# A change to a kernel

A Trainium2 kernel in raw Bass. Each change is traced through the code before it is run; then its result is given, and at the end why.

## The inputs

From the reference program:

~~~python
kernel_name = 'mk_prb_d1_jaxref_r8_0222c1'
~~~

The reference program's inputs, by name, type and shape:

~~~text
L0_attn_q_input: float32 [4, 512, 256]
L0_attn_Wq: float32 [256, 256]
L0_attn_bq: float32 [256]
L0_attn_Wk: float32 [16, 256]
L0_attn_bk: float32 [16]
L0_attn_Wv: float32 [16, 256]
L0_attn_bv: float32 [16]
L0_attn_Wo: float32 [256, 256]
L0_attn_bo: float32 [256]
L0_ffn_w_router: float32 [256, 32]
L0_ffn_corr_bias: float32 [32]
L0_ffn_gate_w: float32 [32, 256, 176]
L0_ffn_up_w: float32 [32, 256, 176]
L0_ffn_down_w: float32 [32, 176, 256]
L0_ffn_sh_gate_w: float32 [256, 352]
L0_ffn_sh_up_w: float32 [256, 352]
L0_ffn_sh_down_w: float32 [352, 256]
~~~

## The kernel

This version passes the check below. Parts that the changes do not touch are left out, as marked.

~~~python
from contextlib import ExitStack
import numpy as np
import concourse.bass as bass
from concourse import mybir
F32 = mybir.dt.float32
BF16 = mybir.dt.bfloat16
F16 = mybir.dt.float16
U32 = mybir.dt.uint32
I32 = mybir.dt.int32
ALU = mybir.AluOpType
ACT = mybir.ActivationFunctionType
AX = mybir.AxisListType.X
P = 128
B, T, D = 4, 512, 256
# ... lines 15 to 33 left out
NSLOT = ((NTOK * TOPK) // SR + E - 1 + SUB - 1) // SUB
# ... lines 35 to 49 left out
NST = 4
# ... lines 51 to 58 left out
EARLY_ROUTING, EARLY_CLEARS = 10, 18
CLEARED = (NSLOT + NPAD - 1) // NPAD
# ... lines 61 to 69 left out
VRQ = 99
# ... lines 71 to 73 left out
class Once:
    def __init__(self, eng):
        self.eng, self.top = eng, {}
    def wait_ge(self, sem, value):
        if value > self.top.get(id(sem), 0):
            self.top[id(sem)] = value
            self.eng.wait_ge(sem, value)
class Chain:
    def __init__(self, sem):
        self.sem, self.n = sem, 0
    def mark(self, ins):
        ins.then_inc(self.sem, 1)
# ... lines 86 to 90 left out
        self.used, self.last_of = {}, [None] * 8
        self.count = [0] * 9
        self.before = {}
# ... lines 94 to 98 left out
        self.before[key] = [u for u in dict.fromkeys(self.last_of[k] for k in banks) if u]
        speaker = banks[0] if speaker is None else speaker
        self.count[speaker] += 1
        self.used[key] = (speaker, self.count[speaker])
# ... lines 103 to 105 left out
def merged(a, b):
    out, j = [], 0
    for i, f in enumerate(a):
# ... lines 109 to 118 left out
def max_steps(b):
    if b == 0:
        return [("maxu", b, i, h0, nh, 2) for i, nh in enumerate((4, 2, 1, 1)) for h0 in range(0, NH, nh * 2)]
    return [("maxu", b, i, h0, nh, 1) for g in range(NG) for i, nh in enumerate((4, 2, 1, 1))
# ... lines 123 to 136 left out
def attend_steps(units, streams):
    out, late, due = [], None, []
    for b, groups in units:
        place, done, fill = 0, [0] * len(streams[b]), streams[b]
        def filler():
            nonlocal place
            place += 1
            for n, (p0, p1, steps) in enumerate(fill):
# ... lines 145 to 147 left out
        for g in groups:
            for j in range(IT):
                for half in range(2 if T - j * P > 256 else 1):
                    out.append(("S", b, g, j, half))
                    if half == 0:
# ... lines 153 to 156 left out
                if late is not None:
                    out.append(("PV", *late))
# ... lines 159 to 164 left out
            if b + 2 < B:
                out.append(("stack", b + 2, g))
        assert done == [len(s) for _, _, s in fill], (b, done)
    return out + [("PV", *late)] + [s for d in due for s in d] + [("heads", *late[:2])]
def slots_of(j):
    return range(RS * j, RS * (j + 1))
def round_of(j):
    a, b = 2 * j, 2 * j + 1
    gated = [("turn_gated", a), ("turn_gated", b)]
    if j == 0:
        return [("turn", 2), ("turn", 3)] + gated
    if j == ROUNDS - 1:
        return [("gate_up", a), ("down", j - 1), ("gate_up", b)] + [gated[0], ("late_scores", 0), gated[1],
                ("late_scores", 1), ("down", j)]
    return [("gate_up", a), ("gate_up", b), ("down", j - 1), ("turn", a + 2), ("turn", b + 2)] + gated
def make_plan():
    steps = [("stats", 0), ("stats", 1), ("norm", 0), ("rows_act", 0), ("stats", 2), ("norm", 1), ("rows_act", 1),
             ("stats", 3)]
    first = [(0, KC), (0, 0), (0, 1)]
    steps += [("proj1", *u) for u in first] + [("norm", 2), ("norm", 3), ("rows", 2), ("rows", 3), ("stats", 4), ("stats", 5)]
    steps += [("proj2", *u) for u in first] + [("gate", 0, 0), ("up", 0, 0), ("norm", 4), ("rows", 4), ("stats", 6)]
    steps += [("proj3", *u) for u in first] + [("stack", 0, 0), ("gate", 0, 1), ("up", 0, 1), ("norm", 5), ("rows", 5)]
    steps += [("stats", 7), ("norm", 6), ("rows", 6), ("norm", 7), ("rows", 7), ("gated", 0, 0), ("gated", 0, 1), ("masks",)]
    steps += [("gate", 0, 2), ("up", 0, 2), ("values", 0), ("gated", 0, 2)]
    steps += proj_steps((1, KC), (1, 0), (1, 1)) + [("values", 1), ("stack", 1, 0)]
    clears = [("clear", n) for n in range(CLEARED)]
    routing = [*[("groups", n) for n in range(3)], ("group_max",), *[("gtop", n) for n in range(4)], ("rmask",),
               *[("mtop", n) for n in range(4)], ("combine",), ("totals",), ("ranks",), ("offsets",), ("slot_experts",),
               *[("places", n) for n in range(6)]]
    steps += gate_steps(1)[:7]
    early = proj_steps((2, KC), (3, KC)) + [("values", 2), ("values", 3), ("sigmoid",)]
    later = gate_steps(1)[7:] + proj_steps((2, 0), (2, 1)) + gate_steps(2) + proj_steps((3, 0), (3, 1))
    others = early + merged(later, routing[:EARLY_ROUTING])
    steps += merged(merged(max_steps(0), others), clears[:EARLY_CLEARS])
# ... lines 199 to 210 stand in the diff
         (0, 48, sends[cuts[1]:cuts[2]]), (1, 31, load_steps(12, FIRST_LATE)),
         (39, 47, [*load_steps(FIRST_LATE, 23), ("load", 29), ("load", 30), ("load", 23)]),
         (40, 41, [("spread",)]), (44, 45, [("experts",)])],
        [(0, 2, [("down", B - 1, 2), ("down", B - 1, 3)]), (1, 8, [*[("down", b, i) for i in range(IT)], ("load", 27), ("load", 28)]),
         (4, 5, [("first_rows",)])],
    ]
    steps += attend_steps([(0, range(NG)), (1, range(NG)), (2, range(NG))], streams)
    ends = [("load", 24), ("down", B - 1, 0), ("attT", b, 0), ("down", B - 1, 1), ("attT", b, 1),
            *load_steps(25, 27)]
    steps += merged(ends, sends[cuts[2]:]) + attend_steps([(B - 1, range(LATE_GROUPS, NG))], streams)
    steps += [("load", 31), ("sa", 0), ("sa", 1), *[("sb", i) for i in range(RS)]]
    tail = attend_steps([(B - 1, range(LATE_GROUPS))], {B - 1: []}) + [("attT", B - 1, 0), ("attT", B - 1, 1)]
    plan = Plan()
    scores = maxes = firsts = 0
    def oldest():
        return min(SINGLES, key=lambda k: plan.taken[k])
    def place(kind, *a):
        nonlocal scores, maxes, firsts
        plan.add(kind, *a)
        if kind == "norm":
            for t in (2 * a[0], 2 * a[0] + 1):
                plan.bank(("norm", t), t % (4 if t < 8 else 2))
        elif kind in ("proj1", "values", "gate", "up"):
            plan.bank(("proj" if kind == "proj1" else kind, *a), 4 + firsts % 4)
            firsts += 1
        elif kind == "maxu" and a[0] == 0:
            plan.bank(("maxu", *a), 2 * (maxes % 2), 2 * (maxes % 2) + 1)
            maxes += 1
        elif kind == "sa":
            plan.bank((kind, *a), a[0] % 2)
        elif kind == "sb":
            plan.bank((kind, *a), (2, 3, 0, 1)[a[0]])
        elif kind in ("maxu", "down", "attT", "totals", "ranks", "experts"):
            plan.bank((kind, *a), oldest())
        elif kind in ("mrows", "heads"):
            plan.bank((kind, *a), oldest())
        elif kind == "S":
            plan.bank(("S", *a), 2 * (scores % 2), 2 * (scores % 2) + 1)
            scores += 1
        elif kind == "PV" and a[2] == 0:
# ... lines 251 to 273 left out
def build(nc, x, first, proj, tables, shared, sdn, wts, out):
    plan = make_plan()
    nth, used, before = plan.nth, plan.used, plan.before
    with ExitStack() as ctx:
        def sb(name, shape, dt=F32):
            return ctx.enter_context(nc.sbuf_tensor(name, shape, dt))
        def sbv(name, shape, dt=F32):
            return sb(name, shape, dt)[tuple(slice(None) for _ in shape)]
        def sem(name):
            return ctx.enter_context(nc.semaphore(name))
        def sems(name, n):
            return [sem(f"{name}{i}") for i in range(n)]
# ... lines 286 to 317 left out
        mask_sb = sbv("mask_sb", [P, 5, P], BF16)
        sdn_sb = sb("sdn_sb", [P, len(SH), D])
        posu = sbv("posu", [P, NT, 8], U32)
        stage = sbv("stage", [P, NST, ROW])
# ... lines 322 to 380 left out
        for g in range(NG):
            dies.append((start + g * ST_GROUP * T // 2, start + (g + 1) * ST_GROUP * T // 2, ("S", 2, g, IT - 1, 0)))
# ... lines 383 to 392 left out
        for g in range(LATE_GROUPS, NG):
            dies.append((start + g * ST_GROUP * T // 2, start + (g + 1) * ST_GROUP * T // 2, ("S", B - 1, g, IT - 1, 0)))
# ... lines 395 to 417 left out
        index = mx.rearrange("p a b c -> p (a b c)")[:, 0:NIX * RS].bitcast(U32).rearrange("p (a b) -> p a b", a=NIX)
        weight = slot_view(NIX * RS * (E + 1)).rearrange("p (a b c) -> p a b c", a=NIX, b=RS)
        assert slot_at[0] <= KC * NTOK
        rows_of_two = [(c, D * i) for c in range(KC) for i in range(IT)]
        ys = [attT[:, c, at:at + D] for c, at in rows_of_two[:NY]]
        second_gu = [attT[:, :, 2 * T:2 * T + 2 * M], sgu_flat[:, 0:GU].rearrange("p (a b) -> p a b", a=KC)]
        first_rest = [v[i * SR:i * SR + MR, 0:D] for v in (bo_sb, first_k.bitcast(F32)) for i in range(2)]
        second_dn = [sgu_flat[:, GU:GU + D], sgu_flat[:, GU + D:GU + 2 * D], attT[:, 1, 2 * D:3 * D], attT[:, 1, 3 * D:4 * D]]
        second_rest = [last_hidden[i * SR:i * SR + MR, 2, c * D:(c + 1) * D] for c in range(2) for i in range(2)]
        bank = ctx.enter_context(nc.psum_tensor("bank", [P, 8, 512], F32))
        rows_d = nc.dram_tensor("rows_d", [NTOK, ROW], F32).ap()
        q_d = nc.dram_tensor("q_d", [B, 3, D, T], BF16).ap()
        k_d = nc.dram_tensor("k_d", [B, 3, HD, T], BF16).ap()
        m_d = nc.dram_tensor("m_d", [3, NH * T], BF16).ap()
        xg_d = nc.dram_tensor("xg_d", [CLEARED * NPAD * P, ROW], F32).ap()
        acc_d = [nc.dram_tensor(f"acc_d{i}", [SUB * FULL, D], F32).ap() for i in range(2)]
        x_v = x.rearrange("(t p) d -> p t d", p=P)
        filled, emptied = sems("filled", 8), sems("emptied", 9)
        x_in = sems("x_in", len(X_CUTS))
        first_in, proj_in, tables_in, shared_in, sdn_in = [
            sem(n) for n in ("first_in", "proj_in", "tables_in", "shared_in", "sdn_in")]
        row_out, qk_out, max_in = sems("row_out", 4), sems("qk_out", NPB), sems("max_in", 2)
        stacked = [sems(f"stacked{b}_", NG) for b in range(B)]
        comb_out, init_in, cleared = sem("comb_out"), sem("init_in"), sem("cleared")
        loaded, stored, gathered, added = sem("loaded"), sems("stored", NOB), sems("gathered", 2), sems("added", NY)
        part_in = sems("part_in", 2 * PIECES)
        fetched, sent = sems("fetched", NST), sems("sent", NST)
        second_gu_done, second_dn_done, second_rest_done, first_done, weight_done, scaled_done = [
            sem(n) for n in ("second_gu_done", "second_dn_done", "second_rest_done", "first_done", "weight_done", "scaled_done")]
        merged_done, out_done, halves_done, max_kept, restored, ones_done = [
            sem(n) for n in ("merged_done", "out_done", "halves_done", "max_kept", "restored", "ones_done")]
        dve_step, act_step, pool_step = sem("dve_step"), sem("act_step"), sem("pool_step")
        pool_ready, dve_ready, mask_ready, bias_ready = sem("pool_ready"), sem("dve_ready"), sem("mask_ready"), sem("bias_ready")
        stats_done, rstd_done, norm_done, values_done = sem("stats_done"), sem("rstd_done"), sem("norm_done"), sem("values_done")
        high_done, mid_done = sem("high_done"), sem("mid_done")
# ... lines 453 to 458 stand in the diff
            sem(n) for n in ("ntile_done", "below_ready", "below_done", "ends_ready", "offs_ready")]
        slot_experts_done, spread_ready, places_ready, places_done, tokens_ready = [
            sem(n) for n in ("slot_experts_done", "spread_ready", "places_ready", "places_done", "tokens_ready")]
        pad_ready, sigmoid_done, silu_done = [sem(n) for n in ("pad_ready", "sigmoid_done", "silu_done")]
        proj_units = [s[1:] for s in plan.steps if s[0] == "proj1"]
        score_units = [s[1:] for s in plan.steps + plan.tail if s[0] == "S"]
        sub_by = {u: "dve" if u[0] == 0 or u[1] == KC else "pool" for u in proj_units}
        sub_nth = {u: sum(sub_by[v] == sub_by[u] for v in proj_units[:i + 1]) for i, u in enumerate(proj_units)}
        qk_nth = {u: i for i, u in enumerate(proj_units)}
        px_of = {u: i for i, u in enumerate(score_units)}
        grp = sfc[:, :, 0:E].rearrange("p t (g k) -> p t g k", k=GE)
        selb2 = selb.rearrange("p t e -> p (t e)")
        def heads_of(j, half):
            if T - j * P > 256:
                return (2 * half, 2 * half + 1), 1
# ... lines 474 to 479 stand in the diff
            return q_late[:, h // 2, h % 2 * T:(h % 2 + 1) * T] if is_late(b, h // ST_GROUP) else qs[b % 2][:, h, :]
        def keys_of(b, g):
            return k_late if is_late(b, g) else ks[b % 3]
        def sums_of(b, g):
            return o_rows[1 if is_late(b, g) else 2 * (b == B - 1)][:, g % 2, :]
        def acc_of(i):
            return i % 2 if i < NSLOT - LAST else 0
        def slot_before(i):
            return next((j for j in range(i - 1, -1, -1) if acc_of(j) == acc_of(i)), None)
        def rows_of(j):
            return xg_d[RS * j * P:RS * (j + 1) * P, :].rearrange("(s p) c -> p s c", p=P)
        def all_stored(w):
            for n in range(NOB):
                w.wait_ge(stored[n], 16 * ORES.count(n))
        def first_experts_dead(w):
            k, n = used["sb", RS * DEAD_FROM - 1]
            w.wait_ge(filled[k], n)
            w.wait_ge(second_gu_done, RS * DEAD_FROM)
            downs_done(w, DEAD_FROM - 1)
        def downs_done(w, j):
            for s in range(2):
                k, n = used["sd", j, s]
                w.wait_ge(filled[k], n)
        def piece(h):
            return slice(h * NT * D // PIECES, (h + 1) * NT * D // PIECES)
        def part_of(a, q):
            n = E * WCOL - (2 * SUB - SUB * a - q) * NT * D
            return weights[:, n:n + NT * D]
        def tokens_of(rows, h, n=1):
            b, t = TAIL_ORDER[h // 2], h % 2 * IT // 2
            return rows[b * T:(b + 1) * T, :].rearrange("(p t) d -> p (t d)", t=IT)[:, t * D:(t + n * IT // 2) * D]
        def load_parts(eng, w):
            downs_done(w, ROUNDS - 1)
            for a in (1, 0):
                last = max(i for i in range(NSLOT) if acc_of(i) == a)
                w.wait_ge(added[last % NY], 16 * (last // NY + 1))
# ... lines 516 to 519 left out
        def sync_program(eng):
            w = Once(eng)
            for n, (t0, t1) in enumerate(X_CUTS):
# ... lines 523 to 535 left out
            def stack(b, g):
# ... lines 537 to 540 left out
                if b >= 2:
                    heads = slice(g * ST_GROUP, (g + 1) * ST_GROUP)
                    k, n = used["S", b - 2, g, IT - 1, 0]
# ... lines 544 to 554 left out
            def fetch(t):
# ... lines 556 to 559 left out
                w.wait_ge(sent[t % NST], 16 * TOPK * (t // NST))
                eng.dma_start(stage[:, t % NST, :], rows_d[t * P:(t + 1) * P, :]).then_inc(fetched[t % NST], 16)
            def load(n):
                if n == 0:
# ... lines 564 to 567 left out
                    w.wait_ge(pv_done, nth["PV", 0, NG - 1, IT - 1])
# ... lines 569 to 584 left out
            def load_rows(j):
                if j == 1:
                    for n in range(NST):
                        w.wait_ge(sent[n], 16 * TOPK * NT // NST)
                    w.wait_ge(pv_done, nth["PV", B - 1, NG - 1, IT - 1])
# ... lines 590 to 638 left out
            eng.dma_start(q_late[96:VRQ, 0:EVEN, :], m_d.rearrange("j (e c) -> j e c", e=NH // 2)[:, 0:EVEN, :]).then_inc(restored, 16)
# ... lines 640 to 644 left out
        def scalar_program(eng):
# ... lines 646 to 700 left out
            def exps(b, g, j, half):
                k, n = used["S", b, g, j, half]
                u = px_of[b, g, j, half]
                wide = (T - j * P) * heads_of(j, half)[1]
# ... lines 705 to 707 left out
                if u >= NPX:
                    w.wait_ge(pv_done, nth[("PV", *score_units[u - NPX][:3])])
                w.wait_ge(filled[k], n)
                eng.activation(pexp_of(b, g, u)[:, :, 0:wide], bank[:, k:k + 2, 0:wide], ACT.Exp).then_inc(emptied[k], 1)
            def head_rows(b, g):
                at = b * NG + g - 2
                if b < B - 1 and at >= 0 or is_late(b, g) and g >= 2:
                    k2, n2 = used["heads", at // NG, at % NG]
                    w.wait_ge(filled[k2], n2)
                w.wait_ge(pv_done, nth["PV", b, g, IT - 1])
                eng.copy(sums_of(b, g), bank[:, O_BANK, :]).then_inc(emptied[HEADS_SUM], 1)
            def turned_heads(b, half):
                k, n = used["attT", b, half]
                w.wait_ge(filled[k], n)
                eng.copy(attT[:, :, b * T + half * 2 * P:b * T + (half + 1) * 2 * P].rearrange("p c (i t) -> p i c t", t=P),
# ... lines 723 to 783 left out
            def take(kind, *a):
# ... lines 785 to 797 left out
                elif kind == "masks":
                    w.wait_ge(tables_in, 16)
                    eng.copy(mask_sb, masks32).then_inc(mask_ready, 1)
# ... lines 801 to 806 left out
                elif kind == "first_rows":
                    for n in range(NST):
                        w.wait_ge(sent[n], 16 * TOPK * NT // NST)
                    eng.dma_start(xg[0][:, 0:2, :], rows_of(0)[:, 0:2, :]).then_inc(gathered[0], 16)
                    eng.dma_start(xg[0][:, 2:4, :], rows_of(0)[:, 2:4, :]).then_inc(gathered[0], 16)
                elif kind == "S":
                    exps(*a)
                elif kind == "PV" and a[2] == IT - 1:
# ... lines 815 to 865 left out
        def vector_program(eng):
# ... lines 867 to 878 left out
            def statistics(g):
                piece = next(n for n, (t0, t1) in enumerate(X_CUTS) if t0 <= 2 * g < t1)
# ... lines 881 to 887 left out
            def normalize(g):
                for t in (2 * g, 2 * g + 1):
# ... lines 890 to 895 left out
                    eng.tensor_scalar(xn[:, t % NXN, :], xin[:, t, :], mv[:, t, 0:1], rstd[:, t:t + 1],
                                      ALU.subtract, ALU.mult).then_inc(norm_done, 1)
# ... lines 898 to 908 left out
                                  ALU.subtract).then_inc(low_done["dve"], 1)
            def values(b):
                k, n = used["values", b]
                vr = bank[:, k, 0:IT * (HD + E)].rearrange("p (t c) -> p t c", t=IT)
                w.wait_ge(pool_ready, 2)
                w.wait_ge(filled[k], n)
                eng.tensor_tensor(v_sb[:, b * IT:(b + 1) * IT, 0:HD], vr[:, :, 0:HD],
                                  bv_sb.unsqueeze(1).to_broadcast([P, IT, HD]), ALU.add).then_inc(values_done, 1)
            def maximum(b, i, h0, nh, pair):
                k, n = used["maxu", b, i, h0, nh, pair]
                if b >= 2:
                    k2, n2 = used["mrows", b - 2]
                    w.wait_ge(filled[k2], n2)
                w.wait_ge(filled[k], n)
                wide = nh * (i + 1) * P
                eng.tensor_reduce(
                    mx[:, b % 2, h0:h0 + nh * pair, i].rearrange("p (k h) -> p k h", k=pair),
                    bank[:, k:k + pair, 0:wide].rearrange("p k (h s) -> p k h s", h=nh), AX, ALU.max).then_inc(emptied[k], 1)
            def clamp(b):
                k, n = used[max_steps(b)[-1]]
                w.wait_ge(emptied[k], n)
                eng.tensor_scalar(mx[:, b % 2], mx[:, b % 2], -BIG / 10, -1.0, ALU.max, ALU.mult).then_inc(clamp_done, 1)
            def max_parts(b):
                k, n = used["mrows", b]
                i, rows = b % 2, NH * IT
                w.wait_ge(filled[k], n)
                eng.tensor_copy(mrow[0:rows, 0, :], bank[0:rows, k, 0:P]).then_inc(emptied[k], 1)
                if b >= 2:
                    w.wait_ge(max_in[i], 48)
                w.wait_ge(emptied[k], n)
                own.mark(eng.tensor_copy(mpart[0:rows, i, 0, :], mrow[0:rows, 0, :]))
                w.wait_ge(dve_step, own.n)
                own.mark(eng.tensor_tensor(mrow[0:rows, 1, :], mrow[0:rows, 0, :], mpart[0:rows, i, 0, :], ALU.subtract))
                w.wait_ge(dve_step, own.n)
                own.mark(eng.tensor_copy(mpart[0:rows, i, 1, :], mrow[0:rows, 1, :]))
# ... lines 944 to 949 stand in the diff
                o4 = bank[:, k, :].rearrange("p (i h c) -> p i h c", i=IT, h=ST_GROUP)
                w.wait_ge(filled[k], n)
                own.mark(eng.tensor_scalar(lrec[:, s], o4[:, :, :, HD], 1.0 / BIG, None, ALU.max))
                w.wait_ge(dve_step, own.n)
                own.mark(eng.reciprocal(lrec[:, s], lrec[:, s]))
                if b == B - 1:
                    k2, n2 = used["down", b, IT - 1]
                    w.wait_ge(filled[k2], n2)
                elif b:
                    k2, n2 = used["attT", b - 1, 1]
                    w.wait_ge(filled[k2], n2)
                w.wait_ge(dve_step, own.n)
                eng.tensor_tensor(att[b][:, :, g * 64:g * 64 + 64].rearrange("p i (h c) -> p i h c", h=ST_GROUP),
                                  o4[:, :, :, 0:HD], lrec[:, s].unsqueeze(3).to_broadcast([P, IT, ST_GROUP, HD]),
                                  ALU.mult).then_inc(emptied[k], 1)
            def top(src, dst, done, quarter):
                ts = range(IT * quarter, IT * quarter + IT)
                for t in ts:
                    own.mark(eng.max(top8[:, t, :], src[:, t, :]))
                w.wait_ge(dve_step, own.n)
                for t in ts:
                    ins = eng.match_replace(dst[:, t, :], top8[:, t, :], src[:, t, :], HUGE)
                ins.then_inc(done, 1)
            def counts():
                k, n = used["totals",]
                w.wait_ge(filled[k], n)
                eng.tensor_reduce(cnt, bank[:, k, :].rearrange("p (t e) -> p e t", e=E), AX, ALU.add).then_inc(emptied[k], 1)
            def ranks():
                k, n = used["ranks",]
                w.wait_ge(filled[k], n)
                eng.tensor_copy(pos, bank[:, k, :].rearrange("p (t e) -> p t e", e=E)).then_inc(emptied[k], 1)
                k, n = used["totals",]
                w.wait_ge(emptied[k], n)
                own.mark(eng.tensor_scalar(ntile_raw[:, 0], cnt, (SR - 1) / 2, 1.0 / SR, ALU.add, ALU.mult))
                w.wait_ge(dve_step, own.n)
# ... lines 985 to 997 left out
            def spread_experts():
                w.wait_ge(slot_experts_done, 1)
                eng.tensor_copy(spread.rearrange("p (q r) -> p q r", q=SUB),
                                ecol[:, 0:SUB].unsqueeze(2).to_broadcast([P, SUB, SR])).then_inc(spread_ready, 1)
# ... lines 1002 to 1016 left out
            def gated(b, c):
# ... lines 1018 to 1021 left out
                eng.tensor_tensor(hidden[b][0:m, c, :], sh_act[0:m, u % 2, :], bank[0:m, k2, :],
                                  ALU.mult).then_inc(emptied[k2], 1)
# ... lines 1024 to 1033 left out
            def slot_gated(i):
# ... lines 1035 to 1040 left out
                eng.tensor_tensor(tile[:, s * P:(s + 1) * P], sg[s][:, 0:P], bank[:, k, M:M + P], ALU.mult)
                eng.tensor_tensor(tile[:, 2 * P + s * SR:2 * P + s * SR + MR], sg[s][:, P:M], bank[:, k, M + P:2 * M],
                                  ALU.mult).then_inc(emptied[k], 1)
            def round_weights(j):
# ... lines 1045 to 1048 left out
                own.mark(eng.tensor_tensor(weight[:, j % NIX, :, 0:E], iota_sb.unsqueeze(1).to_broadcast([P, RS, E]),
                                           eid[:, RS * j:RS * (j + 1)].unsqueeze(2).to_broadcast([P, RS, E]), ALU.is_equal))
                w.wait_ge(dve_step, own.n)
                own.mark(eng.tensor_tensor(weight[:, j % NIX, :, 0:E], weight[:, j % NIX, :, 0:E],
                                           xg[j % 2][:, :, D:TOKEN], ALU.mult))
# ... lines 1054 to 1059 left out
                    w.wait_ge(emptied[k2], n2)
                    k2, n2 = used["down", B - 2, IT - 1]
                    w.wait_ge(filled[k2], n2)
                    all_stored(w)
                    w.wait_ge(loaded, 16 * E)
                second[i] = eng.value_load(erow[0:1, 1, i:i + 1]) & (E - 1)
                if i >= NCP:
                    k, n = used["sb", i - NCP]
                    w.wait_ge(filled[k], n)
                eng.tensor_copy(second_gu[i % NCP], weights[:, bass.ds(second[i] * WCOL, GU)].rearrange(
                    "p (a b) -> p a b", a=KC)).then_inc(second_gu_done, 1)
            def second_down(i):
                if i >= RS:
                    downs_done(w, i // RS - 1)
                eng.tensor_copy(second_dn[i % RS], weights[:, bass.ds(second[i] * WCOL + GU, D)]).then_inc(second_dn_done, 1)
            def second_down_rest(i):
                if i == 0:
                    k, n = used["down", B - 1, IT - 1]
                    w.wait_ge(filled[k], n)
                if i >= RS:
                    downs_done(w, i // RS - 1)
                rows = slice(i % 2 * SR, i % 2 * SR + MR)
                eng.tensor_copy(second_rest[i % RS], weights[rows, bass.ds(second[i] * WCOL + GU + D, D)]
                                ).then_inc(second_rest_done, 1)
            for kind, *a in plan.steps:
                if kind == "stats":
                    statistics(*a)
                elif kind == "norm":
                    normalize(*a)
                elif kind == "proj2" and sub_by[tuple(a)] == "dve":
                    split_rest(*a)
                elif kind == "proj3" and sub_by[tuple(a)] == "dve":
                    split_low(*a)
                elif kind == "values":
# ... lines 1094 to 1099 stand in the diff
                    max_parts(*a)
                elif kind == "heads":
                    heads(*a)
                elif kind == "group_max":
                    w.wait_ge(pairs_ready, 6)
                    own.mark(eng.tensor_reduce(gsum[:, :, 0:G], pairs.rearrange("p k t g -> p t g k"), AX, ALU.max))
                elif kind == "gtop":
                    w.wait_ge(dve_step, own.n)
                    top(gsum, gsel, gtop_done, *a)
                elif kind == "mtop":
                    w.wait_ge(masked_ready, 1)
                    top(masked, picked, mtop_done, *a)
                elif kind == "totals":
                    counts()
                elif kind == "ranks":
                    ranks()
                elif kind == "offsets":
                    w.wait_ge(below_ready, 1)
                    eng.tensor_reduce(offs, cmp_a, AX, ALU.add).then_inc(below_done, 1)
                elif kind == "slot_experts":
                    slot_experts()
                elif kind == "places":
                    places(*a)
                elif kind == "spread":
                    spread_experts()
                elif kind == "experts":
                    expert_numbers()
                elif kind == "masks":
                    constants_ready()
                    token_numbers()
                elif kind == "gated":
                    gated(*a)
                elif kind == "down":
                    with_bias(*a)
# ... lines 1134 to 1179 left out
        def gpsimd_program(eng):
# ... lines 1181 to 1201 left out
            def group_pairs(n):
                if n == 0:
# ... lines 1204 to 1206 left out
                    own.mark(eng.tensor_tensor(sfc[:, :, 0:E], scores, cb_sb.unsqueeze(1).to_broadcast([P, NT, E]), ALU.add))
                    w.wait_ge(pool_step, own.n)
                for i, (a, c) in enumerate((((0, 1), (0, 2)), ((0, 3), (1, 2)), ((1, 3), (2, 3)))[n]):
                    eng.tensor_tensor(pairs[:, 2 * n + i], grp[:, :, :, a], grp[:, :, :, c], ALU.add).then_inc(pairs_ready, 1)
            def group_mask():
# ... lines 1212 to 1214 left out
                own.mark(eng.tensor_scalar(gsel[:, :, 0:G], gsel[:, :, 0:G], -1.0, BIG, ALU.add, ALU.mult))
                w.wait_ge(pool_step, own.n)
                eng.tensor_tensor(masked[:, :, 0:E].rearrange("p t (g k) -> p t g k", k=GE), grp,
                                  gsel[:, :, 0:G].unsqueeze(3).to_broadcast([P, NT, G, GE]), ALU.add).then_inc(masked_ready, 1)
            def combine():
# ... lines 1220 to 1223 left out
                eng.tensor_tensor(comb[:, :, 0:E], sel, scores, ALU.mult).then_inc(comb_ready, 1)
            def offsets():
                w.wait_ge(ntile_done, 1)
                eng.tensor_tensor(cmp_a, ltri_sb, ntile.unsqueeze(1).to_broadcast([P, E, E]), ALU.mult).then_inc(below_ready, 1)
                w.wait_ge(below_done, 1)
                eng.tensor_tensor(ends, offs, ntile, ALU.add).then_inc(ends_ready, 1)
                eng.tensor_scalar(offs, offs, float(SR), 1.0, ALU.mult, ALU.add).then_inc(offs_ready, 1)
            def places():
# ... lines 1232 to 1234 left out
                own.mark(eng.tensor_tensor(pos, pos, offs.unsqueeze(1).to_broadcast([P, NT, E]), ALU.add))
                w.wait_ge(pool_step, own.n)
                eng.tensor_tensor(pos, pos, sel, ALU.mult).then_inc(places_ready, 1)
            pace = 0
            def send(t, k):
# ... lines 1240 to 1242 left out
                w.wait_ge(fetched[t % NST], 16 * (t // NST + 1))
                w.wait_ge(pv_done, pace)
                eng.indirect_dma_start(
                    out=xg_d[:, :], out_offset=bass.IndirectOffsetOnAxis(ap=posu[:, t, k:k + 1], axis=0),
                    in_=stage[:, t % NST, :], in_offset=None).then_inc(sent[t % NST], 16)
            for kind, *a in plan.steps:
                if kind == "stats":
                    if a[0] == 1:
                        deviations(0)
                        w.wait_ge(proj_in, 16)
                        eng.tensor_scalar(bq_sb, bq_sb, SCALE, None, ALU.mult).then_inc(bias_ready, 1)
                    if a[0]:
                        deviations(*a)
                elif kind == "proj2" and sub_by[tuple(a)] == "pool":
                    split_rest(*a)
                elif kind == "proj3" and sub_by[tuple(a)] == "pool":
# ... lines 1259 to 1271 left out
                elif kind == "PV":
# ... lines 1273 to 1296 left out
        def tensor_program(eng):
            w = Once(eng)
            def keep_busy(k, n):
                w.wait_ge(mask_ready, 1)
                for _ in range(n):
                    eng.matmul(bank[:, k, :], mask_sb[:, 0, :], mask_sb[:, 0:4, :].rearrange("p a b -> p (a b)"),
                               start=True, stop=True, skip_group_check=True)
# ... lines 1304 to 1337 left out
            def scores_by_row(b, i, h0, nh, pair):
                key = ("maxu", b, i, h0, nh, pair)
                k, n = used[key]
                wide = (i + 1) * P
                w.wait_ge(stacked[b][0], 16 * 12)
                if b >= 2 and h0 >= ST_GROUP:
                    w.wait_ge(stacked[b][h0 // ST_GROUP], 16 * 6)
                w.wait_ge(mask_ready, 1)
                for k2, n2 in before[key]:
                    w.wait_ge(emptied[k2], n2)
                for p in range(pair):
                    for h in range(nh):
                        eng.matmul(bank[:, k + p, h * wide:(h + 1) * wide],
                                   qs[b % 2][0:96, h0 + p * nh + h, i * P:(i + 1) * P], ks[b % 3][0:96, 0:wide],
                                   start=True, stop=True, skip_group_check=True)
                        ins = eng.matmul(bank[:, k + p, (h + 1) * wide - P:(h + 1) * wide], mask_sb[:, 0, :],
                                         mask_sb[:, 1, :], start=False, stop=True, skip_group_check=True)
                ins.then_inc(filled[k], 1)
            def turn_max(b):
                k, n = used["mrows", b]
                for k2, n2 in before["mrows", b]:
                    w.wait_ge(emptied[k2], n2)
                w.wait_ge(clamp_done, b + 1)
                eng.transpose(bank[0:NH * IT, k, 0:P], mx[:, b % 2].rearrange("p h i -> p (h i)"),
                              id_sb).then_inc(filled[k], 1)
            def scores_by_key(b, g, j, half):
                k, n = used["S", b, g, j, half]
                heads, per = heads_of(j, half)
                c0, wide = j * P, T - j * P
                if not is_late(b, g):
                    w.wait_ge(dve_ready, 3)
                    w.wait_ge(max_in[b % 2], 48 * (b // 2 + 1))
                else:
                    w.wait_ge(restored, 16 * 11)
                    w.wait_ge(ones_done, 1)
                for k2, n2 in before["S", b, g, j, half]:
                    w.wait_ge(emptied[k2], n2)
# ... lines 1375 to 1382 stand in the diff
            def weigh_values(b, g, j):
                c0, wide = j * P, T - j * P
                w.wait_ge(values_done, b + 1)
                if j == 0:
                    for k2, n2 in before["O", b, g]:
                        w.wait_ge(emptied[k2], n2)
# ... lines 1389 to 1397 stand in the diff
                ins.then_inc(pv_done, 1)
            def turn_heads(b, g):
                k, n = used["heads", b, g]
                k2, n2 = used["O", b, g]
                for k3, n3 in before["heads", b, g]:
                    w.wait_ge(emptied[k3], n3)
                if (b, g) == (B - 1, LATE_GROUPS - 1):
                    keep_busy(k, BUSY_LATE[0])
                w.wait_ge(emptied[k2], n2)
                for i in range(IT):
                    ins = eng.transpose(bank[:, k, i * P:(i + 1) * P], sums_of(b, g)[:, i * P:(i + 1) * P], id_sb)
                ins.then_inc(filled[k], 1)
            def turn_attention(b, half):
                k, n = used["attT", b, half]
                for k2, n2 in before["attT", b, half]:
                    w.wait_ge(emptied[k2], n2)
                k2, n2 = used["heads", b, LATE_GROUPS - 1 if b == B - 1 else NG - 1]
                if (b, half) == (B - 1, 0):
                    keep_busy(k, BUSY_LATE[1])
                w.wait_ge(emptied[k2], n2)
                for i in range(2 * half, 2 * half + 2):
                    for c in range(KC):
                        ins = eng.transpose(bank[:, k, ((i % 2) * KC + c) * P:((i % 2) * KC + c + 1) * P],
                                            att[b][:, i, c * P:(c + 1) * P], id_sb)
                ins.then_inc(filled[k], 1)
            def totals():
                k, n = used["totals",]
                for k2, n2 in before["totals",]:
                    w.wait_ge(emptied[k2], n2)
                w.wait_ge(selb_ready, 1)
                eng.matmul(bank[:, k, :], mask_sb[:, 4, :], selb2, start=True, stop=True).then_inc(filled[k], 1)
            def ranks():
                k, n = used["ranks",]
                for k2, n2 in before["ranks",]:
                    w.wait_ge(emptied[k2], n2)
                eng.matmul(bank[:, k, :], mask_sb[:, 3, :], selb2, start=True, stop=True, skip_group_check=True)
                for t in range(NT - 1):
                    m = NT - 1 - t
                    ins = eng.matmul(bank[:, k, (t + 1) * E:].rearrange("p (t e) -> p t e", e=E), mask_sb[:, 4, :],
                                     selb[:, t, :].unsqueeze(1).to_broadcast([P, m, E]), start=False, stop=True,
                                     skip_group_check=True)
# ... lines 1439 to 1447 left out
            def gate_up(half, b, c):
                at, m = SH[c]
                at += 2 * M if half == "up" else 0
                k, n = used[half, b, c]
                w.wait_ge(shared_in, 16)
                for k2, n2 in before[half, b, c]:
# ... lines 1454 to 1458 left out
            def shared_rows(b, tokens, out_rows):
                for c, (_, m) in enumerate(SH):
                    k2, n2 = used["up", b, c]
                    w.wait_ge(emptied[k2], n2)
                    ins = eng.matmul(out_rows, hidden[b][0:m, c, tokens], sdn_sb[0:m, c, :],
                                     start=(c == 0), stop=(b == B - 1 and c == len(SH) - 1), skip_group_check=True)
                return ins
            def attended_rows(b, tokens, out_rows, first):
                k2, n2 = used["attT", b, 1]
                w.wait_ge(emptied[k2], n2)
                for c in range(KC):
                    ins = eng.matmul(out_rows, attT[:, c, b * T:(b + 1) * T][:, tokens], wo_sb[:, c, :],
                                     start=first and c == 0, stop=(c == KC - 1), skip_group_check=True)
# ... lines 1472 to 1506 left out
            def slot_gate_up(i):
# ... lines 1508 to 1522 left out
                for c in range(KC):
                    eng.matmul(bank[0:SR, k, 0:2 * M], rows[:, c, 0:SR],
                               weights[:, bass.ds(expert[i] * WCOL + c * 2 * M, 2 * M)],
                               start=(c == 0), stop=(c == KC - 1), skip_group_check=True)
                    ins = eng.matmul(bank[SR:P, k, 0:2 * M], rows[:, c, SR:P], second_gu[i % NCP][:, c, :],
                                     start=(c == 0), stop=(c == KC - 1), skip_group_check=True)
# ... lines 1529 to 1539 left out
            def round_down(j):
# ... lines 1541 to 1546 left out
                for i in slots_of(j):
                    (k, _), turned, at = used["sd", j, i % 2], hT[i // 2 % 2], i % RS // 2 * D
                    w.wait_ge(second_dn_done, i + 1)
                    eng.matmul(bank[0:SR, k, at:at + D], turned[:, i % 2, 0:SR], weights[:, bass.ds(expert[i] * WCOL + GU, D)],
                               start=(at == 0), stop=False, skip_group_check=True)
                    eng.matmul(bank[SR:P, k, at:at + D], turned[:, i % 2, SR:P], second_dn[i % RS],
                               start=(at == 0), stop=False, skip_group_check=True)
                w.wait_ge(first_done, RS * (j + 1))
                w.wait_ge(second_rest_done, RS * (j + 1))
                for i in slots_of(j):
                    (k, _), turned, at = used["sd", j, i % 2], hT[i // 2 % 2], i % RS // 2 * D
                    rest = slice(i % 2 * SR, i % 2 * SR + MR)
                    eng.matmul(bank[0:SR, k, at:at + D], turned[rest, 2, 0:SR], first_rest[i % RS],
                               start=False, stop=True, skip_group_check=True)
                    ins = eng.matmul(bank[SR:P, k, at:at + D], turned[rest, 2, SR:P], second_rest[i % RS],
                                     start=False, stop=True, skip_group_check=True)
                    if at:
                        ins.then_inc(filled[k], 1)
            def take(kind, *a):
# ... lines 1566 to 1575 left out
                elif kind == "S":
                    scores_by_key(*a)
                elif kind == "PV":
# ... lines 1579 to 1644 left out
def kernel(**inputs):
    import concourse.bacc as bacc
    from concourse.bass_utils import run_bass_kernel_spmd
    a = {k.removeprefix("L0_").removeprefix("attn_").removeprefix("ffn_"): np.asarray(v) for k, v in inputs.items()}
# ... lines 1649 to 1669 left out
    arrays = {f"in_{k}": np.ascontiguousarray(v) for k, v in arrays.items()}
    nc = bacc.Bacc("TRN2", target_bir_lowering=False, num_devices=1, dynamic_dma_scratch_size=8192)
    args = [nc.dram_tensor(k, v.shape, mybir.dt.from_np(v.dtype), kind="ExternalInput").ap()
            for k, v in arrays.items()]
# ... lines 1674 to 1677 left out
~~~

## The check

Each version is built for the chip and then run in the instruction-level simulator with its race detector on. The run must end, and the outputs must be finite and agree with the reference within bounds. A version can fail by a data race, a semaphore race, a deadlock, NaN or inf, wrong values, a read of memory that it has not written, or a refusal by the build. The simulator fills memory that was never written with NaN and refuses most reads of bytes that still belong to an earlier tile.

## Change 1, to the kernel above

~~~diff
--- before.py
+++ after.py
@@ -199,12 +199,13 @@
     last = gate_steps(3)
     steps += [("clamp", 0)] + last[:2] + [last[3], ("mrows", 0), last[2], ("max_out", 0)] + last[4:] + [("warm",)]
     sends = send_steps(0, NT)
-    cuts = [len(sends) * n // 48 for n in (6, 27, 47)]
+    cuts = [len(sends) * n // 48 for n in (7, 26, 45)]
     starts = merged([("zero", n) for n in range(2 * ZEROED)], [("copy", n) for n in range(COPIED)])
     b = B - 2
     streams = [
         [(0, 36, max_steps(1) + [("clamp", 1)]), (37, 38, [("mrows", 1)]), (39, 40, [("max_out", 1)]), (1, 29, routing[EARLY_ROUTING:]),
-         (0, 4, clears[EARLY_CLEARS:]), (4, 6, starts[:3]), (7, 20, starts[3:]), (26, 48, sends[:cuts[0]])],
+         (0, 4, clears[EARLY_CLEARS:]), (4, 6, starts[:3]), (7, 20, starts[3:]), (14, 15, sends[:NST]),
+         (26, 48, sends[NST:cuts[0]])],
         [(0, 36, max_steps(2) + [("clamp", 2)]), (37, 38, [("mrows", 2)]), (38, 39, [("max_out", 2)]), (14, 46, [("down", 0, i) for i in range(IT)]),
          (0, 48, sends[cuts[0]:cuts[1]]), (8, 44, load_steps(0, 12))],
         [(0, 36, max_steps(3) + [("clamp", 3)]), (37, 38, [("mrows", 3)]), (38, 39, [("max_out", 3)]), (14, 28, [("down", 1, i) for i in range(IT)]),
@@ -453,6 +454,7 @@
         rest_done = {"dve": sem("rest_dve"), "pool": sem("rest_pool")}
         low_done = {"dve": sem("low_dve"), "pool": sem("low_pool")}
         clamp_done, mpart_done, pv_done = sem("clamp_done"), sem("mpart_done"), sem("pv_done")
+        diagonal_done = sem("diagonal_done")
         pairs_ready, gtop_done, masked_ready, mtop_done, selb_ready, comb_ready = [
             sem(n) for n in ("pairs_ready", "gtop_done", "masked_ready", "mtop_done", "selb_ready", "comb_ready")]
         ntile_done, below_ready, below_done, ends_ready, offs_ready = [
@@ -474,6 +476,9 @@
             return (0, 1, 2, 3), 2
         def is_late(b, g):
             return b == B - 1 and g < LATE_GROUPS
+        def masked_behind(b, g):
+            return b > 0 and not is_late(b, g)
+        masked_nth = {u: i + 1 for i, u in enumerate(u for u in score_units if masked_behind(*u[:2]))}
         def pexp_of(b, g, u):
             return (pexp_last if is_late(b, g) else pexp_later if b else pexp_first)[u % NPX]
         def query_of(b, h):
@@ -944,6 +949,20 @@
                 w.wait_ge(dve_step, own.n)
                 eng.tensor_tensor(mpart[0:rows, i, 2, :], mrow[0:rows, 1, :], mpart[0:rows, i, 1, :],
                                   ALU.subtract).then_inc(mpart_done, 1)
+            def mask_diagonal(b, g, j, half):
+                k, n = used["S", b, g, j, half]
+                wide, per = T - j * P, heads_of(j, half)[1]
+                tile = pexp_of(b, g, px_of[b, g, j, half])[:, :, 0:per * wide].rearrange("q p (m t) -> q p m t", m=per)[:, :, :, 0:P]
+                keep = mask_sb[:, 3, :].unsqueeze(1).unsqueeze(1).to_broadcast([P, 2, per, P])
+                w.wait_ge(emptied[k], n)
+                eng.scalar_tensor_tensor(tile, tile, 2.0, keep, ALU.min, ALU.mult).then_inc(diagonal_done, 1)
+            diagonals = 0
+            def mask_until(last):
+                nonlocal diagonals
+                for u, n in masked_nth.items():
+                    if n > diagonals and px_of[u] <= last:
+                        mask_diagonal(*u)
+                        diagonals = n
             def heads(b, g):
                 k, n = used["heads", b, g]
                 s = g % 2
@@ -1094,6 +1113,10 @@
                     values(*a)
                 elif kind == "maxu":
                     maximum(*a)
+                elif kind == "S":
+                    mask_until(px_of[tuple(a)] - 1)
+                elif kind == "PV":
+                    mask_until(px_of[(*a, 1 if T - a[2] * P > 256 else 0)])
                 elif kind == "clamp":
                     clamp(*a)
                 elif kind == "mrows":
@@ -1375,8 +1398,10 @@
                 for p in range(2):
                     for m in range(per):
                         h = g * ST_GROUP + heads[p * per + m]
-                        eng.matmul(bank[:, k + p, m * wide:(m + 1) * wide], keys_of(b, g)[0:VRQ, c0:c0 + P],
-                                   query_of(b, h)[0:VRQ, c0:T], start=True, stop=True, skip_group_check=True)
+                        ins = eng.matmul(bank[:, k + p, m * wide:(m + 1) * wide], keys_of(b, g)[0:VRQ, c0:c0 + P],
+                                         query_of(b, h)[0:VRQ, c0:T], start=True, stop=True, skip_group_check=True)
+                        if masked_behind(b, g):
+                            continue
                         ins = eng.matmul(bank[:, k + p, m * wide:m * wide + P], mask_sb[:, 0, :], mask_sb[:, 2, :],
                                          start=False, stop=True, skip_group_check=True)
                 ins.then_inc(filled[k], 1)
@@ -1389,9 +1414,12 @@
                 for h in range(ST_GROUP):
                     half = h // 2 if wide > 256 else 0
                     heads, per = heads_of(j, half)
-                    k2, n2 = used["S", b, g, j, half]
                     at = heads.index(h)
-                    w.wait_ge(emptied[k2], n2)
+                    if masked_behind(b, g):
+                        w.wait_ge(diagonal_done, masked_nth[b, g, j, half])
+                    else:
+                        k2, n2 = used["S", b, g, j, half]
+                        w.wait_ge(emptied[k2], n2)
                     ins = eng.matmul(bank[32 * h:32 * h + 32, O_BANK, c0:T], v_sb[:, b * IT + j, :],
                                      pexp_of(b, g, px_of[b, g, j, half])[:, at // per, at % per * wide:(at % per + 1) * wide],
                                      start=(j == 0), stop=True, skip_group_check=True)
~~~

### Trace

1. The hunks in order.
- Plan: `cuts` goes from (6, 27, 47) to (7, 26, 45), and `sends[:NST]` gets its own window (14, 15) in stream 0. This touches `stage`, `fetched` and the order on the DMA queues.
- New semaphore `diagonal_done`.
- `masked_behind` and `masked_nth`: a 1-based count of score units with b > 0 that are not late.
- Vector: `mask_diagonal` and `mask_until` rewrite the `pexp` tiles in place with `mask_sb[:, 3, :]`.
- Vector dispatch: "S" and "PV" steps call `mask_until`.
- Tensor `scores_by_key`: the mask matmul is skipped for masked units, and `ins` becomes the score matmul.
- Tensor `weigh_values`: the wait on `emptied` becomes a wait on `diagonal_done`.

2. Plan windows. Do the five slices still cover `sends` exactly once? They are `[:NST]`, `[NST:cuts[0]]`, `[cuts[0]:cuts[1]]`, `[cuts[1]:cuts[2]]` and `[cuts[2]:]`. With NST = 4 the cover is exact as long as cuts[0] >= 4. cuts[0] is len*7//48, so a length of 28 or more is enough. There are NT = 16 tiles (2048/128), each with a fetch and TOPK sends, so the length is at least 32. No step is lost or doubled.

3. Are the first four steps safe at place 14? `send_steps` is left out. If they are fetches, each waits `sent[t % NST] >= 0` and then reads `rows_d`; the waits in lines 556-559 are left out. Routing after EARLY_ROUTING holds mtop 1-3, combine, totals, ranks, offsets, slot_experts and six places, 14 steps over places 1 to 29. By place 14 about six have gone by, and combine is the fourth. So a fetch waiting on combine's result waits on an earlier plan step. If a scatter were among them it would stand before the places steps. The slice length NST, equal to the number of stage slots, fits four fetches. The unseen lines settle the rest.

4. The count in `masked_nth`. The generator runs over `score_units` in plan order, and (1, 0, 0, 0) gets 1. Unit j=0 has halves 0 and 1 (512 > 256), j=1 also (384), j=2 one (256 is not > 256), j=3 one: six units per (b, g). `mask_until` walks the same dictionary with `n > diagonals and px_of[u] <= last`, so instruction n raises the semaphore to n. Only the Vector engine increments it, in FIFO order. The wait `diagonal_done >= masked_nth[...]` can be met only by the right increments; there is no semaphore race here.

5. Does `PV` mask everything it needs? `px_of[(*a, 1 if T - a[2] * P > 256 else 0)]` names the last half: j=0 gives half 1, j=2 gives half 0. These match `range(2 if T - j * P > 256 else 1)`. At (1, 0, 0) both halves, counts 1 and 2, have been issued by the PV step. The last masked units, (3, NG-1, 3, 0), are covered by the trailing `("PV", *late)` of `attend_steps`. The tail has only late units, which `masked_behind` excludes, and they keep the old PE mask and wait.

6. Can the new Vector wait deadlock? At step S(u) the Vector engine waits for the exp of u-1: `w.wait_ge(emptied[k], n)`. That exp waits on PE's scores for u-1 and on PV of unit u-1-NPX. Those belong to earlier plan positions in the passing order. PE's PV waits on a mask issued at the same or an earlier plan position, which itself needs only earlier exps. Every new edge points backward or to an issue at the same position, so no cycle is formed by the printed lines.

7. Data races on `pexp`. Exp writes the tile and increments `emptied[k]`; the mask waits for that count, reads and writes the same tile, and increments `diagonal_done`; PV waits for it. Reuse of the slot by exp u+NPX waits `pv_done` of u's PV, which lies after the mask. The dropped `emptied` wait in PV is implied through the Vector wait. Bank reuse still waits separately over `before[...]`. The exp reads the bank, not the mask, so releasing the bank before the mask is sound.

8. `mask_sb` read by Vector with no `mask_ready` wait printed there. It is written by the ScalarE copy at step masks. PE waits `mask_ready` in `scores_by_row` before any later score, then `filled` reaches exp, and `emptied` reaches Vector. The chain orders the read.

9. Operand legality. `tile` is [128, 2, per, 128], with `per*wide` at most 512 (per=1, wide 512 or 384; per=2, wide 256 or 128). `keep` broadcasts to the same shape by zero steps. That is three free dimensions, as in the `heads` product. Both inputs are SBUF from partition 0, so the quadrant hang that the Trainium skill's VectorE page describes does not apply. Output and input are the identical pattern, not shifted. The Trainium skill's table of 2-port modes does not list this op; the exact overlay is element by element in any case.

10. Range. Without the mask, an entry above the diagonal may exceed 1, since the row maximum in `scores_by_row` is causal. `ALU.min` with 2.0 comes first, so even a large finite entry becomes 2 and then 0. Kept entries are about 1 at most and pass unchanged. For a query that has a kept key, an inf would need a score some 88 above the row maximum.

11. PSUM. The score matmul has start and stop true with no second write, and `ins` is the last matmul of the loop in both branches, so `filled` still fires once after all of them.

12. Is `mask_sb[:, 3, :]` the right keep mask? Partition is key s, column is query t; s < t is needed, diagonal excluded. `ranks` uses it as stationary: out[m] sums mask3[k, m]*selb[k], so the direction k before m is right. Whether k = m is included is in the host tables, left out. `offs, float(SR), 1.0, ALU.mult, ALU.add` adds 1 to the offset, which fits an exclusive rank made one-based; that would zero the diagonal and make token 0's sum zero. An inclusive rank with a larger subtraction in the left-out places code is also possible. This is the one open suspicion, and it stays open.

13. Weighing. Order, counts and shapes close. The riskiest access is the in-place write of `pexp`, closed by `w.wait_ge(diagonal_done, masked_nth[b, g, j, half])`. The remaining hazard is the diagonal of mask 3, which would show as wrong values. The clamp at 2.0 shows care for the unmasked entries, and nothing printed proves the mask strict, so a pass is forecast with real doubt.

Verdict before the run: it passes the check (chance of passing: 62 in 100).

### Result

The version was refused by the build.

~~~text
AssertionError: scalar_tensor_tensor: in0 lowers to [[4096, 128], [2048, 2], [256, 2], [1, 128]], which has 3 free dimensions of more than one element; the compiler back end takes at most two besides the partition dimension (contiguous dimensions merge: slice or rearrange the operand so that they do, or issue one scalar_tensor_tensor per outer index) (the compiler back end: "ScalarTensorTensor instruction requires 2D or 3D inputs")
  line 1648, in build: block.vector(vector_program)
  line 1117, in vector_program: mask_until(px_of[tuple(a)] - 1)
  line 964, in mask_until: mask_diagonal(*u)
  line 958, in mask_diagonal: eng.scalar_tensor_tensor(tile, tile, 2.0, keep, ALU.min, ALU.mult).then_inc(diagonal_done, 1)
~~~

## Why change 1 failed

Another version passed the same check. Against the failing version (the hunks that bear on the fault; 3 others are left out):

~~~diff
--- before.py
+++ after.py
@@ -949,20 +945,6 @@
                 w.wait_ge(dve_step, own.n)
                 eng.tensor_tensor(mpart[0:rows, i, 2, :], mrow[0:rows, 1, :], mpart[0:rows, i, 1, :],
                                   ALU.subtract).then_inc(mpart_done, 1)
-            def mask_diagonal(b, g, j, half):
-                k, n = used["S", b, g, j, half]
-                wide, per = T - j * P, heads_of(j, half)[1]
-                tile = pexp_of(b, g, px_of[b, g, j, half])[:, :, 0:per * wide].rearrange("q p (m t) -> q p m t", m=per)[:, :, :, 0:P]
-                keep = mask_sb[:, 3, :].unsqueeze(1).unsqueeze(1).to_broadcast([P, 2, per, P])
-                w.wait_ge(emptied[k], n)
-                eng.scalar_tensor_tensor(tile, tile, 2.0, keep, ALU.min, ALU.mult).then_inc(diagonal_done, 1)
-            diagonals = 0
-            def mask_until(last):
-                nonlocal diagonals
-                for u, n in masked_nth.items():
-                    if n > diagonals and px_of[u] <= last:
-                        mask_diagonal(*u)
-                        diagonals = n
             def heads(b, g):
                 k, n = used["heads", b, g]
                 s = g % 2
@@ -1113,10 +1095,6 @@
                     values(*a)
                 elif kind == "maxu":
                     maximum(*a)
-                elif kind == "S":
-                    mask_until(px_of[tuple(a)] - 1)
-                elif kind == "PV":
-                    mask_until(px_of[(*a, 1 if T - a[2] * P > 256 else 0)])
                 elif kind == "clamp":
                     clamp(*a)
                 elif kind == "mrows":
@@ -1398,10 +1376,8 @@
                 for p in range(2):
                     for m in range(per):
                         h = g * ST_GROUP + heads[p * per + m]
-                        ins = eng.matmul(bank[:, k + p, m * wide:(m + 1) * wide], keys_of(b, g)[0:VRQ, c0:c0 + P],
-                                         query_of(b, h)[0:VRQ, c0:T], start=True, stop=True, skip_group_check=True)
-                        if masked_behind(b, g):
-                            continue
+                        eng.matmul(bank[:, k + p, m * wide:(m + 1) * wide], keys_of(b, g)[0:VRQ, c0:c0 + P],
+                                   query_of(b, h)[0:VRQ, c0:T], start=True, stop=True, skip_group_check=True)
                         ins = eng.matmul(bank[:, k + p, m * wide:m * wide + P], mask_sb[:, 0, :], mask_sb[:, 2, :],
                                          start=False, stop=True, skip_group_check=True)
                 ins.then_inc(filled[k], 1)
@@ -1414,12 +1390,9 @@
                 for h in range(ST_GROUP):
                     half = h // 2 if wide > 256 else 0
                     heads, per = heads_of(j, half)
+                    k2, n2 = used["S", b, g, j, half]
                     at = heads.index(h)
-                    if masked_behind(b, g):
-                        w.wait_ge(diagonal_done, masked_nth[b, g, j, half])
-                    else:
-                        k2, n2 = used["S", b, g, j, half]
-                        w.wait_ge(emptied[k2], n2)
+                    w.wait_ge(emptied[k2], n2)
                     ins = eng.matmul(bank[32 * h:32 * h + 32, O_BANK, c0:T], v_sb[:, b * IT + j, :],
                                      pexp_of(b, g, px_of[b, g, j, half])[:, at // per, at % per * wide:(at % per + 1) * wide],
                                      start=(j == 0), stop=True, skip_group_check=True)
~~~

The fault is the access pattern of `tile` in `mask_diagonal`, given to `eng.scalar_tensor_tensor(tile, tile, 2.0, keep, ALU.min, ALU.mult)`. The deciding rule comes from the message: this instruction takes at most two free dimensions of more than one element besides the partitions, after contiguous ones merge.

By `wide, per = T - j * P, heads_of(j, half)[1]`:
- j=0 and j=1 have `per` 1, so the head dimension has one element and two dimensions remain.
- j=2 has wide 256 and `per` 2. The slice `[:, :, :, 0:P]` keeps 128 of each 256, so nothing merges. That fits the reported `[2048, 2], [256, 2], [1, 128]`; the step of 2048 comes from the layout of the `pexp` tile, which is not printed.
- j=3 has wide 128, so by the merge rule its heads merge in `tile`.

The traceback passes through `mask_until(px_of[tuple(a)] - 1)`, the "S" branch. The reported step of 256 makes the refused unit a j=2 unit, likely (1, 0, 2, 0), met at the S step of (1, 0, 3, 0).

The passing version deletes `mask_diagonal`, `mask_until` and both dispatch branches. It masks every unit again with the matmul of `mask_sb[:, 0, :]` and `mask_sb[:, 2, :]`, and `weigh_values` waits on `emptied` again. The offending instruction is gone, so this is a cure by withdrawal; no legal form of the Vector mask was tried.

On a chip. The build refuses this version, so no program exists and nothing reaches a chip.

The trace in hindsight. Step 9 went wrong: "That is three free dimensions, as in the `heads` product." It assumed that a shape taken by `tensor_tensor` in `heads` is also taken by `scalar_tensor_tensor`, a different instruction, and closed operand legality on that likeness. It also did not lower the pattern per j. `heads_of` returns 1 or 2, and `T - j * P` gives 512, 384, 256 and 128. With the slice to `0:P`, only j=2 keeps three unmerged dimensions in `tile`, so one general sentence hid the failing unit. The printed code gives the step of 256 and the counts; the limit itself is stated by the message.

Steps 4 to 8, 10 and 11 concern a program that was never built, so no run tests them. Step 12's doubt whether `mask_sb[:, 3, :]` keeps the diagonal stays open (not run). The passing version has no such use as a keep mask. The final weighing put its doubt there instead of on the new instruction. Step 13's "Order, counts and shapes close" is false for the shapes, since it rests on step 9.

To carry over. When a change adds a `scalar_tensor_tensor` on a sliced, multi-head tile, lower each operand for every loop value, merge contiguous dimensions, and count the free ones against that instruction's own limit of two rather than against what `tensor_tensor` takes.
